# A change to a kernel

A Trainium2 kernel in Tile for eight cores. Each change is traced through the code before it is run; then its result is given, and at the end why.

## The inputs

From the reference program:

~~~python
kernel_name = 'mk_adaln_d1_jaxref_r4_19d30b'
~~~

The reference program's inputs, by name, type and shape, before any split over the cores:

~~~text
L0_attn_x: bfloat16 [1, 4096, 256]
L0_attn_W_attn: bfloat16 [256, 768]
L0_attn_W_proj: bfloat16 [256, 256]
L0_ffn_W: bfloat16 [256, 256]
L0_ffn_b: bfloat16 [256]
L0_ffn_lora_down: bfloat16 [4, 100]
L0_ffn_lora_up: bfloat16 [50, 4]
L0_ffn_down_aux: bfloat16 [100, 256]
L0_ffn_up_aux: bfloat16 [256, 50]
L0_c: bfloat16 [1, 256]
L0_wmod: bfloat16 [256, 1536]
~~~

## The kernel

This version passes the check below. Lines that stand in the diff are not repeated here, as marked.

~~~python
import math
import numpy as np
import concourse.bass as bass
# ... lines 4 to 9 stand in the diff
AF = mybir.ActivationFunctionType
OP = mybir.AluOpType
AX = mybir.AxisListType
GROUPS = [list(range(8))]
T, C, HD = 4096, 256, 16
NB = T // 128
NC = T // 512
SCALE = 0.25
SHIFT_RAW = 48.0 / SCALE
DEN_LIMIT = 1.0e37
def input_shard_spec():
    return {}
def kernel(tc: tile.TileContext, ins: dict, outs: list) -> None:
    nc = tc.nc
    out = outs[0]
    x = ins["L0_attn_x"]
    pid = nc.partition_id()
    import contextlib
    with contextlib.ExitStack() as es:
# ... lines 29 to 41 stand in the diff
        xv = x[0].rearrange("(b p) c -> p b c", p=128)
        wmod = const.tile([128, 2, 1536], BF, name="wmod")
        wmv = ins["L0_wmod"].rearrange("(k p) n -> p k n", p=128)
# ... lines 45 to 74 stand in the diff
                                fill=0.0, base=0, channel_multiplier=1)
        cmask = const.tile([128, 128], BF, name="cmask")
        nc.gpsimd.memset(cmask[:], 1.0)
        nc.gpsimd.affine_select(out=cmask[:], in_=cmask[:], pattern=[[1, 128]], compare_op=OP.is_ge,
                                fill=0.0, base=0, channel_multiplier=-1)
        mneg = const.tile([128, 128], BF, name="mneg")
        nc.gpsimd.memset(mneg[:], 0.0)
        nc.gpsimd.affine_select(out=mneg[:], in_=mneg[:], pattern=[[-1, 128]], compare_op=OP.is_ge,
                                fill=-1.0e30, base=0, channel_multiplier=1)
        onesh = const.tile([128, 2, 32], BF, name="onesh")
        nc.gpsimd.memset(onesh[:], 0.0)
        nc.gpsimd.memset(onesh[:, 0, 0:16], 1.0)
        nc.gpsimd.memset(onesh[:, 1, 16:32], 1.0)
        kbias = const.tile([128, 1], F32, name="kbias")
        krow = const.tile([128, 4], F32, name="krow")
        nc.gpsimd.memset(krow[:], 0.0)
        nc.gpsimd.affine_select(out=krow[:], in_=krow[:], pattern=[[-32, 4]], compare_op=OP.not_equal,
                                fill=1.0, base=-16, channel_multiplier=1)
        nc.vector.reduce_sum(kbias[:], krow[:], axis=AX.X)
        dt_tile = const.tile([128, 640], BF, name="dt")
        mp = [const.tile([128, 4, 128], BF, name=f"mp{i}") for i in range(2)]
        for t in mp:
            nc.gpsimd.memset(t[:], 0.0)
        vp = big.tile([128, NB, 64], BF, name="vp")
        nc.gpsimd.memset(vp[:], 0.0)
        dd = const.tile([128, 640], F32, name="dd")
        nc.gpsimd.iota(dd[:], pattern=[[1, 640]], base=-15, channel_multiplier=-1,
                       allow_small_or_imprecise_dtypes=True)
        u = const.tile([128, 640], F32, name="du")
        nc.vector.tensor_scalar(u[:], dd[:], 1e-9, 496.0, op0=OP.max, op1=OP.min)
        nc.scalar.activation(u[:], u[:], AF.Ln, scale=1.0 / 496.0)
        nc.scalar.activation(u[:], u[:], AF.Exp, scale=1.0 / math.e)
        nc.vector.tensor_scalar(u[:], u[:], -1.0, 1.0, op0=OP.mult, op1=OP.add)
        m1 = const.tile([128, 640], F32, name="dm1")
        nc.vector.tensor_scalar(m1[:], dd[:], 0.0, None, op0=OP.is_le)
        nc.vector.tensor_tensor(u[:], u[:], m1[:], op=OP.max)
        nc.vector.tensor_scalar(m1[:], dd[:], -15.0, None, op0=OP.is_ge)
        nc.vector.tensor_tensor(u[:], u[:], m1[:], op=OP.mult)
        nc.vector.tensor_scalar(m1[:], dd[:], 496.0, None, op0=OP.is_lt)
        nc.vector.tensor_tensor(dt_tile[:], u[:], m1[:], op=OP.mult)
        sg = const.tile([128, 2], F32, name="sg")
        nc.scalar.activation(sg[:], ccol[:], AF.Exp, scale=-1.0)
        nc.vector.tensor_scalar(sg[:], sg[:], 1.0, None, op0=OP.add)
        nc.vector.reciprocal(sg[:], sg[:])
        sl = const.tile([128, 2], F32, name="sl")
        nc.vector.tensor_tensor(sl[:], sg[:], ccol[:], op=OP.mult)
        s3 = const.tile([128, 2, 3], BF, name="s3")
        res = const.tile([128, 2], F32, name="res")
        nc.vector.tensor_copy(s3[:, :, 0], sl[:])
        nc.vector.tensor_tensor(res[:], sl[:], s3[:, :, 0], op=OP.subtract)
        nc.vector.tensor_copy(s3[:, :, 1], res[:])
        nc.vector.tensor_tensor(res[:], res[:], s3[:, :, 1], op=OP.subtract)
        nc.vector.tensor_copy(s3[:, :, 2], res[:])
        modp = prep_tile([128, 8, 3])
        for vi, v in enumerate((0, 1, 3, 4)):
            for cc in range(2):
                for k in range(2):
                    nc.tensor.matmul(modp[:, 2 * vi + cc, :], wmod[:, k, 256 * v + 128 * cc:256 * v + 128 * cc + 128],
                                     s3[:, k, :], start=(k == 0), stop=(k == 1))
        modc = const.tile([128, 4, 2], F32, name="modc")
        nc.vector.reduce_sum(modc[:].rearrange("p a b -> p (a b)"), modp[:], axis=AX.X)
        nc.vector.tensor_scalar(modc[:, 1::2, :], modc[:, 1::2, :], 1.0, None, op0=OP.add)
        sa_, ca_, sb_, cb_ = 0, 1, 2, 3
        wq = const.tile([128, 2, 128], BF, name="wq")
        wk = const.tile([128, 2, 128], BF, name="wk")
        nc.vector.memset(wq[:], 0.0)
        nc.vector.memset(wk[:], 0.0)
        for k in range(2):
            for t, w in ((0, wq), (1, wk)):
                for rep in range(2):
                    nc.vector.tensor_copy(
                        w[:, k, 64 * rep:64 * rep + 64].rearrange("p (h d) -> p h d", h=2)[:, :, 0:16],
                        wl[:, k, t, :].rearrange("p (h d) -> p h d", h=2))
# ... lines 148 to 182 stand in the diff
            mv = work.tile([128, 4, 2], F32, tag="mv", name="mv")
            for a in range(4):
# ... lines 185 to 195 stand in the diff
                    nc.tensor.transpose(tp[:, cc, 128 * a:128 * a + 128], xn[:, a, 128 * cc:128 * cc + 128], ident[:])
            for cc in range(2):
                if c < 2 and cc == 0:
                    nc.scalar.activation(hT[:, cc, 512 * c:512 * c + 512], tp[:, cc, :], AF.Identity,
                                         bias=modc[:, sa_, cc:cc + 1], scale=modc[:, ca_, cc:cc + 1])
# ... lines 201 to 211 stand in the diff
                    nc.tensor.matmul(v_[:, a, :], hT[:, k, 512 * c + 128 * a:512 * c + 128 * a + 128], wl[:, k, 2, :],
# ... lines 213 to 218 stand in the diff
                for a2 in range(4):
                    a = 4 * c + a2
                    kb = max(a - 1, 0)
                    g = 32 * h
                    nc.tensor.matmul(sp[:, a2, :], QT[g:g + 32, 128 * a:128 * a + 128],
                                     KT[g:g + 32, 128 * kb:128 * kb + 128], start=True, stop=(a != 0))
# ... lines 225 to 301 stand in the diff
            for a2 in range(4):
                a = 4 * c + a2
                nk = (a + 1) * 128
                for h in range(2):
                    parts = work.tile([128, 8], F32, tag="parts", name="parts")
                    g = 32 * h
                    nch = (nk + 511) // 512
                    for i in range(nch):
                        w = min(512, nk - 512 * i)
                        sp = prep_tile([128, 512])
                        lastp = i == nch - 1
                        nc.tensor.matmul(sp[:, 0:w], QT[g:g + 32, 128 * a:128 * a + 128],
                                         KT[g:g + 32, 512 * i:512 * i + w], start=True, stop=not lastp)
                        if lastp:
# ... lines 316 to 407 stand in the diff
            h2 = work.tile([128, 2, 128], BF, tag="h2", name="h2")
# ... lines 409 to 422 stand in the diff
~~~

## The check

Each version is built for the chip and then run in the instruction-level simulator with its race detector on. The run must end, and the outputs must be finite and agree with the reference within bounds. A version can fail by a data race, a semaphore race, a deadlock, NaN or inf, wrong values, a read of memory that it has not written, or a refusal by the build. The simulator fills memory that was never written with NaN and refuses most reads of bytes that still belong to an earlier tile. Tile gives a tile its slot at its first write; tiles of one tag take their slots in the order in which the code first writes them, while other ready work may be reordered; a deadlock over slots is found when the kernel is built.

## Change 1, to the kernel above

~~~diff
--- before.py
+++ after.py
@@ -4,6 +4,7 @@
 import concourse.tile as tile
 from concourse import mybir
 from concourse.kernels.custom_comms.mesh import tile_mesh_allgather_device, tile_mesh_alltoall_device
+ENG = mybir.EngineType
 F32 = mybir.dt.float32
 BF = mybir.dt.bfloat16
 I32 = mybir.dt.int32
@@ -29,13 +30,17 @@
         const = es.enter_context(tc.tile_pool(name="const", bufs=1))
         big = es.enter_context(tc.tile_pool(name="big", bufs=1))
         work = es.enter_context(tc.tile_pool(name="work", bufs=2))
-        ppool = es.enter_context(tc.tile_pool(name="ppool", bufs=3))
-        pdpool = es.enter_context(tc.tile_pool(name="pdpool", bufs=2))
-        spool = es.enter_context(tc.tile_pool(name="spsum", bufs=2, space=bass.MemoryType.PSUM))
+        ppool = es.enter_context(tc.tile_pool(name="ppool", bufs=6))
+        pdpool = es.enter_context(tc.tile_pool(name="pdpool", bufs=4))
+        spool = es.enter_context(tc.tile_pool(name="spsum", bufs=3, space=bass.MemoryType.PSUM))
         apool = es.enter_context(tc.tile_pool(name="apsum", bufs=1, space=bass.MemoryType.PSUM))
         prep = es.enter_context(tc.tile_pool(name="prep", bufs=1, space=bass.MemoryType.PSUM))
+        early = [True]
         def prep_tile(shape, dt=F32):
+            if early[0]:
+                return spool.tile(shape, dt, tag="S", name="prep")
             return prep.tile(shape, dt, tag="prep", name="prep")
+        nc.scalar.preload_act_table_set("natural_log_exp_and_others")
         ccol = const.tile([128, 2], BF, name="ccol")
         nc.sync.dma_start(out=ccol[:], in_=ins["L0_c"][0, :].rearrange("(k p) -> p k", p=128))
         xs = big.tile([128, NB, C], BF, name="xs")
@@ -45,30 +50,30 @@
         wl = const.tile([128, 2, 3, 32], BF, name="wl")
         wav = ins["L0_attn_W_attn"].rearrange("(k p) (t r c) -> p k t r c", p=128, t=3, r=8)
         nc.sync.dma_start(out=xs[:, 0:4, :], in_=xv[:, 0:4, :])
-        nc.scalar.dma_start(out=wmod[:, :, 0:512], in_=wmv[:, :, 0:512])
+        nc.sync.dma_start(out=wmod[:, :, 0:512], in_=wmv[:, :, 0:512])
         for k in range(2):
             nc.gpsimd.dma_start(out=wl[:, k], in_=wav[:, k, :, bass.ds(pid, 1), :])
         nc.sync.dma_start(out=xs[:, 4:8, :], in_=xv[:, 4:8, :])
-        nc.scalar.dma_start(out=wmod[:, :, 512:1536], in_=wmv[:, :, 512:1536])
+        nc.sync.dma_start(out=wmod[:, :, 512:1536], in_=wmv[:, :, 512:1536])
         for c in range(2, NC):
             nc.sync.dma_start(out=xs[:, 4 * c:4 * c + 4, :], in_=xv[:, 4 * c:4 * c + 4, :])
         xres = const.tile([128, 4, C], BF, name="xres")
         for p in range(4):
             nc.gpsimd.dma_start(out=xres[:, p, :], in_=x[0][bass.ds(pid * 128 + 1024 * p, 128), :])
         wp = const.tile([32, 8, C], BF, name="wp")
-        nc.scalar.dma_start(out=wp[:], in_=ins["L0_attn_W_proj"].rearrange("(r p) c -> p r c", p=32))
+        nc.sync.dma_start(out=wp[:], in_=ins["L0_attn_W_proj"].rearrange("(r p) c -> p r c", p=32))
         wf = const.tile([128, 2, C], BF, name="wf")
-        nc.scalar.dma_start(out=wf[:], in_=ins["L0_ffn_W"].rearrange("(k p) c -> p k c", p=128))
+        nc.sync.dma_start(out=wf[:], in_=ins["L0_ffn_W"].rearrange("(k p) c -> p k c", p=128))
         ld = const.tile([4, 100], BF, name="ld")
-        nc.scalar.dma_start(out=ld[:], in_=ins["L0_ffn_lora_down"][:, :])
+        nc.sync.dma_start(out=ld[:], in_=ins["L0_ffn_lora_down"][:, :])
         lu = const.tile([50, 4], BF, name="lu")
-        nc.scalar.dma_start(out=lu[:], in_=ins["L0_ffn_lora_up"][:, :])
+        nc.sync.dma_start(out=lu[:], in_=ins["L0_ffn_lora_up"][:, :])
         da = const.tile([100, C], BF, name="da")
-        nc.scalar.dma_start(out=da[:], in_=ins["L0_ffn_down_aux"][:, :])
+        nc.sync.dma_start(out=da[:], in_=ins["L0_ffn_down_aux"][:, :])
         ua = const.tile([128, 2, 50], BF, name="ua")
-        nc.scalar.dma_start(out=ua[:], in_=ins["L0_ffn_up_aux"].rearrange("(k p) c -> p k c", p=128))
+        nc.sync.dma_start(out=ua[:], in_=ins["L0_ffn_up_aux"].rearrange("(k p) c -> p k c", p=128))
         bB = const.tile([128, C], BF, name="bB")
-        nc.scalar.dma_start(out=bB[:], in_=ins["L0_ffn_b"].rearrange("(o c) -> o c", o=1).broadcast_to((128, C)))
+        nc.sync.dma_start(out=bB[:], in_=ins["L0_ffn_b"].rearrange("(o c) -> o c", o=1).broadcast_to((128, C)))
         ident = const.tile([128, 128], BF, name="ident")
         nc.gpsimd.memset(ident[:], 1.0)
         nc.gpsimd.affine_select(out=ident[:], in_=ident[:], pattern=[[-1, 128]], compare_op=OP.is_equal,
@@ -148,35 +153,32 @@
         hT = big.tile([128, 2, T], BF, name="hT")
         KT = big.tile([128, T], BF, name="KT")
         QT = big.tile([128, T], BF, name="QT")
-        Y = big.tile([32, 8, 4, 128], BF, name="Y")
-        dmax = const.tile([32, NC], F32, name="dmax")
-        def rstd_newton(var_ap, n, pool):
-            v = pool.tile([128, n], F32, tag="nv", name="nv")
-            y = pool.tile([128, n], F32, tag="ny", name="ny")
-            t = pool.tile([128, n], F32, tag="nt", name="nt")
-            nc.vector.tensor_scalar(v[:], var_ap, 1e-5, None, op0=OP.add)
-            nc.vector.tensor_scalar(y[:].bitcast(I32), v[:].bitcast(I32), 1, None, op0=OP.logical_shift_right)
-            nc.vector.tensor_scalar(y[:].bitcast(I32), y[:].bitcast(I32), -1.0, float(0x5F3759DF), op0=OP.mult, op1=OP.add)
-            for _ in range(3):
-                nc.vector.tensor_tensor(t[:], y[:], y[:], op=OP.mult)
-                nc.vector.scalar_tensor_tensor(t[:], t[:], -0.5, v[:], op0=OP.mult, op1=OP.mult)
-                nc.vector.scalar_tensor_tensor(y[:], t[:], 1.5, y[:], op0=OP.add, op1=OP.mult)
-            return y
+        dmax = const.tile([128, NC], F32, name="dmax")
+        eps = const.tile([128, 1], F32, name="eps")
+        nc.vector.memset(eps[:], 1e-5)
+        XF = C + 2
+        og = [const.tile([128, XF], BF, name=f"og{i}") for i in range(4)]
+        E = [big.tile([128, 8, XF], BF, name=f"E{i}") for i in range(4)]
+        def rstd_of(var_ap, n):
+            v = work.tile([128, n], F32, tag="nv", name="nv")
+            nc.scalar.activation(v[:], var_ap, AF.Ln, bias=eps[:])
+            nc.scalar.activation(v[:], v[:], AF.Exp, scale=-0.5)
+            return v
         def q_proj(c):
             qp = prep_tile([128, 512])
             for k in range(2):
                 nc.tensor.matmul(qp[:], wq[:, k, :], hT[:, k, 512 * c:512 * c + 512], start=(k == 0), stop=(k == 1))
             nc.vector.tensor_copy(QT[:, 512 * c:512 * c + 512], qp[:])
-        def place_max(c, mx, shift):
-            m = mp[c % 2]
-            ov = m[:].rearrange("p a (r h d) -> p a r h d", r=2, h=2)
+        def put_max(c, mx, shift):
+            ov = mp[c % 2][:].rearrange("p a (r h d) -> p a r h d", r=2, h=2)
             for rep in range(2):
                 nc.vector.tensor_scalar(ov[:, :, rep, :, 16], mx[:], -1.0, -shift, op0=OP.mult, op1=OP.add)
+        def place_max(c):
             qp = prep_tile([128, 512])
             for k in range(2):
                 nc.tensor.matmul(qp[:], wq[:, k, :], hT[:, k, 512 * c:512 * c + 512], start=(k == 0), stop=False)
             for a in range(4):
-                nc.tensor.matmul(qp[:, 128 * a:128 * a + 128], m[:, a, :], ident[:], start=False, stop=(a == 3))
+                nc.tensor.matmul(qp[:, 128 * a:128 * a + 128], mp[c % 2][:, a, :], ident[:], start=False, stop=(a == 3))
             nc.vector.tensor_copy(QT[:, 512 * c:512 * c + 512], qp[:])
         def prep_chunk(c):
             st = work.tile([128, 4, 6], F32, tag="st", name="st")
@@ -185,11 +187,22 @@
                 nc.vector.bn_stats(st[:, a, :], xs[:, 4 * c + a, :])
             for a in range(4):
                 nc.vector.bn_aggr(mv[:, a, :], st[:, a, :])
-            rs = rstd_newton(mv[:, :, 1], 4, work)
+            yield
+            rs = rstd_of(mv[:, :, 1], 4)
             xn = work.tile([128, 4, C], BF, tag="xn", name="xn")
-            for a in range(4):
-                nc.vector.tensor_scalar(xn[:, a, :], xs[:, 4 * c + a, :], mv[:, a, 0:1], rs[:, a:a + 1],
-                                        op0=OP.subtract, op1=OP.mult)
+            if c < 2:
+                for a in range(4):
+                    nc.vector.tensor_scalar(xn[:, a, :], xs[:, 4 * c + a, :], mv[:, a, 0:1], rs[:, a:a + 1],
+                                            op0=OP.subtract, op1=OP.mult)
+            else:
+                nmr = work.tile([128, 4], F32, tag="nmr", name="nmr")
+                nc.vector.scalar_tensor_tensor(nmr[:], mv[:, :, 0], -1.0, rs[:], op0=OP.mult, op1=OP.mult)
+                for a in range(4):
+                    nc.gpsimd.tensor_scalar(xn[:, a, :], xs[:, 4 * c + a, :], rs[:, a:a + 1], nmr[:, a:a + 1],
+                                            op0=OP.mult, op1=OP.add)
+                yield
+                yield
+            yield
             tp = prep_tile([128, 2, 512], BF)
             for cc in range(2):
                 for a in range(4):
@@ -201,11 +214,17 @@
                 else:
                     nc.vector.tensor_scalar(hT[:, cc, 512 * c:512 * c + 512], tp[:, cc, :],
                                             modc[:, ca_, cc:cc + 1], modc[:, sa_, cc:cc + 1], op0=OP.mult, op1=OP.add)
+            yield
             kp = prep_tile([128, 512])
             for k in range(2):
                 nc.tensor.matmul(kp[:], wk[:, k, :], hT[:, k, 512 * c:512 * c + 512], start=(k == 0), stop=(k == 1))
-            nc.vector.tensor_scalar(KT[:, 512 * c:512 * c + 512], kp[:], kbias[:], None, op0=OP.add)
+            if c < 2:
+                nc.scalar.activation(KT[:, 512 * c:512 * c + 512], kp[:], AF.Identity, bias=kbias[:])
+            else:
+                nc.vector.tensor_scalar(KT[:, 512 * c:512 * c + 512], kp[:], kbias[:], None, op0=OP.add)
+            yield
             q_proj(c)
+            yield
             v_ = prep_tile([128, 4, 32])
             for a in range(4):
                 for k in range(2):
@@ -213,6 +232,7 @@
                                      start=(k == 0), stop=(k == 1))
             nc.vector.tensor_copy(vp[:, 4 * c:4 * c + 4, :].rearrange("p a (h d) -> p a h d", h=4)[:, :, 0:4:3, :],
                                   v_[:].rearrange("p a (h d) -> p a h d", h=2))
+            yield
             mx = work.tile([128, 4, 2], F32, tag="mx", name="mx")
             for h in range(2):
                 sp = prep_tile([128, 4, 128])
@@ -225,77 +245,136 @@
                     if a == 0:
                         nc.tensor.matmul(sp[:, a2, :], ident[:], mneg[:], start=False, stop=True)
                 nc.vector.reduce_max(mx[:, :, h], sp[:], axis=AX.X)
-            place_max(c, mx, SHIFT_RAW)
-        def units_of(c):
-            banks = []
+                if h == 0:
+                    yield
+            put_max(c, mx, SHIFT_RAW)
+            yield
+            place_max(c)
+            yield
+        def tiles_of(c):
             d = 4 * c
-            for h in range(2):
-                banks.append([(d, h, 0, 512, 0)])
-            for h in range(2):
-                banks.append([(d + 1, h, 128, 384, 0), (d + 3, h, 384, 128, 384)])
-            for h in range(2):
-                banks.append([(d + 2, h, 256, 256, 0)])
-            for b in range(d - 1, -1, -1):
-                for h in range(2):
-                    banks.append([(b, h, 0, 512, 0)])
-            return banks
-        def attn_chunk(c):
-            banks = units_of(c)
-            acc = apool.tile([64, 512], F32, tag="acc", name="acc")
-            nband = min(4 * c, 4)
-            last_bank = len(banks) - 1
-            n_y = 8 + 2 * nband
-            y_seen = 0
-            den_total = sum(len(bk) for bk in banks)
-            den_seen = 0
-            groups6 = [banks[i:i + 6] for i in range(0, len(banks), 6)]
-            for grp in groups6:
-                P = ppool.tile([128, 6, 512], BF, tag="P", name="P")
-                for half in range(0, len(grp), 3):
-                    tri = grp[half:half + 3]
-                    S = spool.tile([128, 3, 512], F32, tag="S", name="S")
-                    for j, bank in enumerate(tri):
-                        for (b, h, q0, w, col) in bank:
-                            g = 32 * h + 64 * (b % 2)
-                            nc.tensor.matmul(S[:, j, col:col + w], KT[g:g + 32, 128 * b:128 * b + 128],
-                                             QT[g:g + 32, 512 * c + q0:512 * c + 512] if w + q0 == 512 else
-                                             QT[g:g + 32, 512 * c + q0:512 * c + q0 + w],
-                                             start=True, stop=True)
-                    widths = [sum(u[3] for u in bank) for bank in tri]
-                    j = 0
-                    while j < len(tri):
-                        j2 = j
-                        while j2 + 1 < len(tri) and widths[j2 + 1] == widths[j]:
-                            j2 += 1
-                        nc.scalar.activation(P[:, half + j:half + j2 + 1, 0:widths[j]], S[:, j:j2 + 1, 0:widths[j]],
-                                             AF.Exp, scale=SCALE)
-                        j = j2 + 1
-                PD = None
-                for j, bank in enumerate(grp):
-                    for (b, h, q0, w, col) in bank:
-                        diag = b >= 4 * c
-                        if diag:
-                            nc.vector.tensor_tensor(P[:, j, col:col + 128], P[:, j, col:col + 128], cmask[:], op=OP.mult)
-                        nc.tensor.matmul(acc[0:32, q0:q0 + w], onesh[:, h, :], P[:, j, col:col + w],
-                                         start=(den_seen == 0), stop=(den_seen == den_total - 1))
-                        den_seen += 1
-                        off = 512 * c + q0 - 128 * b
-                        wb = min(w, 640 - off)
-                        if wb > 0:
-                            if PD is None:
-                                PD = pdpool.tile([128, 6, 512], BF, tag="PD", name="PD")
-                            nc.vector.tensor_tensor(PD[:, j, col:col + wb], P[:, j, col:col + wb],
-                                                    dt_tile[:, off:off + wb], op=OP.mult)
-                            y_seen += 1
-                            nc.tensor.matmul(acc[32:64, q0:q0 + wb],
-                                             vp[:, b, 32 * h:32 * h + 32], PD[:, j, col:col + wb],
-                                             start=(y_seen == 1), stop=(y_seen == n_y))
-            nc.vector.reduce_max(dmax[:, c:c + 1], acc[0:32, :], axis=AX.X)
-            rc = work.tile([32, 512], F32, tag="rc", name="rc")
-            nc.vector.reciprocal(rc[:], acc[0:32, :])
-            s0 = 4 * (c % 2)
-            nc.vector.tensor_tensor(Y[:, s0:s0 + 4, c // 2, :], acc[32:64, :].rearrange("p (s j) -> p s j", s=4),
-                                    rc[:].rearrange("p (s j) -> p s j", s=4), op=OP.mult)
+            res = [[(d, 0, 512, 0)], [(d + 1, 128, 384, 0), (d + 3, 384, 128, 384)], [(d + 2, 256, 256, 0)]]
+            res += [[(b, 0, 512, 0)] for b in range(d - 1, -1, -1)]
+            return res
+        class Tile_:
+            pass
+        def attention(chunks, bg, on_chunk_end):
+            tl = []
+            for c in chunks:
+                units = tiles_of(c)
+                for i, u in enumerate(units):
+                    t = Tile_()
+                    t.c, t.i, t.u, t.last = c, i, u, i == len(units) - 1
+                    t.w = sum(x[2] for x in u)
+                    tl.append(t)
+                nden, ny = [0] * 4, [0] * 4
+                for t in tl[-len(units):]:
+                    t.den, t.y = [], []
+                    for h in range(2):
+                        for (b, q0, w, col) in t.u:
+                            off = 512 * c + q0 - 128 * b
+                            wb = max(0, min(w, 640 - off))
+                            for i in range(w // 128):
+                                sb = q0 // 128 + i
+                                t.den.append([sb, h, col + 128 * i, nden[sb] == 0, False])
+                                nden[sb] += 1
+                            for i in range(wb // 128):
+                                sb = q0 // 128 + i
+                                t.y.append([sb, h, col + 128 * i, b, ny[sb] == 0, False])
+                                ny[sb] += 1
+                for key in ("den", "y"):
+                    seen = set()
+                    for t in reversed(tl[-len(units):]):
+                        for e in reversed(getattr(t, key)):
+                            if e[0] not in seen:
+                                seen.add(e[0])
+                                e[-1] = True
+            n = len(tl)
+            accs = {}
+            def qk(t):
+                t.S = spool.tile([128, 2, 512], F32, tag="S", name="S")
+                for (b, q0, w, col) in t.u:
+                    for h in range(2):
+                        g = 32 * h
+                        nc.tensor.matmul(t.S[:, h, col:col + w], KT[g:g + 32, 128 * b:128 * b + 128],
+                                         QT[g:g + 32, 512 * t.c + q0:512 * t.c + q0 + w], start=True, stop=True)
+            def exp(t):
+                t.P = ppool.tile([128, 2, 512], BF, tag="P", name="P")
+                nc.scalar.activation(t.P[:, :, 0:t.w], t.S[:, :, 0:t.w], AF.Exp, scale=SCALE)
+            def select(t):
+                for (b, q0, w, col) in t.u:
+                    if b >= 4 * t.c:
+                        nc.gpsimd.affine_select(out=t.P[:, :, col:col + 128], in_=t.P[:, :, col:col + 128],
+                                                pattern=[[0, 2], [1, 128]], compare_op=OP.is_ge, fill=0.0, base=0,
+                                                channel_multiplier=-1)
+            def decay(t):
+                if not t.y:
+                    return
+                t.PD = pdpool.tile([128, 2, 512], BF, tag="PD", name="PD")
+                for (b, q0, w, col) in t.u:
+                    off = 512 * t.c + q0 - 128 * b
+                    wb = max(0, min(w, 640 - off))
+                    if wb:
+                        nc.vector.tensor_tensor(t.PD[:, :, col:col + wb], t.P[:, :, col:col + wb],
+                                                dt_tile[:, off:off + wb].unsqueeze(1).broadcast_to((128, 2, wb)), op=OP.mult)
+            def den(t):
+                if t.c not in accs:
+                    accs[t.c] = apool.tile([128, 2, 128], F32, tag="acc", name="acc")
+                for (sb, h, col, st, sp) in t.den:
+                    nc.tensor.matmul(accs[t.c][32 * sb:32 * sb + 32, 0, :], onesh[:, h, :], t.P[:, h, col:col + 128],
+                                     start=st, stop=sp)
+            def yv(t):
+                for (sb, h, col, b, st, sp) in t.y:
+                    nc.tensor.matmul(accs[t.c][32 * sb:32 * sb + 32, 1, :], vp[:, b, 32 * h:32 * h + 32],
+                                     t.PD[:, h, col:col + 128], start=st, stop=sp)
+            def finish(c):
+                acc = accs[c]
+                ds = work.tile([128, 128], F32, tag="ds", name="ds")
+                ys = work.tile([128, 128], F32, tag="ys", name="ys")
+                nc.vector.tensor_copy(ds[:], acc[:, 0, :])
+                nc.vector.tensor_copy(ys[:], acc[:, 1, :])
+                nc.vector.reduce_max(dmax[:, c:c + 1], ds[:], axis=AX.X)
+                nc.vector.reciprocal(ds[:], ds[:])
+                for i in range(4):
+                    nc.vector.tensor_tensor(Y[c // 2][:, 4 * (c % 2) + i, :], ys[32 * i:32 * i + 32, :],
+                                            ds[32 * i:32 * i + 32, :], op=OP.mult)
+            LA = 2
+            for t in range(-LA, n + 4):
+                if 0 <= t < n:
+                    exp(tl[t])
+                if 0 <= t + LA < n:
+                    if tl[t + LA].i == 0:
+                        bg.need(tl[t + LA].c)
+                    qk(tl[t + LA])
+                if 0 <= t < n:
+                    select(tl[t])
+                if 0 <= t - 2 < n:
+                    den(tl[t - 2])
+                if 0 <= t - 3 < n:
+                    yv(tl[t - 3])
+                    if tl[t - 3].last:
+                        finish(tl[t - 3].c)
+                        on_chunk_end(tl[t - 3].c)
+                bg.step()
+                if 0 <= t - 1 < n:
+                    decay(tl[t - 1])
+        class Background:
+            def __init__(self):
+                self.q = []
+            def add(self, gen, key=None):
+                self.q.append((gen, key))
+            def step(self):
+                if self.q:
+                    try:
+                        next(self.q[0][0])
+                    except StopIteration:
+                        self.q.pop(0)
+            def need(self, key):
+                while any(k == key for _, k in self.q):
+                    self.step()
+            def drain(self):
+                while self.q:
+                    self.step()
         def true_max_chunk(c):
             q_proj(c)
             mx = work.tile([128, 4, 2], F32, tag="mx", name="mx")
@@ -316,92 +395,88 @@
                             nc.tensor.matmul(sp[:, w - 128:w], ident[:], mneg[:], start=False, stop=True)
                         nc.vector.reduce_max(parts[:, i:i + 1], sp[:, 0:w], axis=AX.X)
                     nc.vector.reduce_max(mx[:, a2, h:h + 1], parts[:, 0:nch], axis=AX.X)
-            place_max(c, mx, 0.0)
-        prep_chunk(0)
-        prep_chunk(1)
-        for c in range(NC):
-            attn_chunk(c)
-            if c + 2 < NC:
-                prep_chunk(c + 2)
-        bad = const.tile([32, NC], F32, name="bad")
-        nc.vector.tensor_scalar(bad[:], dmax[:], DEN_LIMIT, None, op0=OP.is_gt)
-        badr = const.tile([32, 1], BF, name="badr")
-        nc.vector.reduce_max(badr[:], bad[:], axis=AX.X)
-        fp = prep_tile([1, 1])
-        nc.tensor.matmul(fp[:], badr[:], cmask[0:32, 127:128], start=True, stop=True)
-        flag = const.tile([1, 1], I32, name="flag")
-        nc.vector.tensor_copy(flag[:], fp[:])
-        fv = nc.values_load(flag[0:1, 0:1], min_val=0, max_val=32) if hasattr(nc, "values_load") else nc.value_load(flag[0:1, 0:1])
-        with tc.If(fv > 0):
-            for c in range(NC):
-                true_max_chunk(c)
-                attn_chunk(c)
+            put_max(c, mx, 0.0)
+            place_max(c)
+        Y = [big.tile([32, 8, 128], BF, name=f"Y{p}") for p in range(4)]
+        YR = [big.tile([32, 8, 128], BF, name=f"YR{p}") for p in range(4)]
         gB = const.tile([128, 2, C], F32, name="gB")
-        for gi, v in enumerate((2, 5)):
-            gp = prep_tile([128, C])
-            n = 0
+        wpg = const.tile([32, 8, C], BF, name="wpg")
+        biasB = const.tile([128, C], F32, name="biasB")
+        weT = const.tile([128, 2, C], BF, name="weT")
+        def weights():
+            for gi, v in enumerate((2, 5)):
+                gp = prep_tile([128, C])
+                n = 0
+                for k in range(2):
+                    for t in range(3):
+                        nc.tensor.matmul(gp[:], s3[:, k, t:t + 1].broadcast_to((128, 128)),
+                                         wmod[:, k, 256 * v:256 * v + 256], start=(n == 0), stop=(n == 5))
+                        n += 1
+                sgn = work.tile([128, C], F32, tag="sgn", name="sgn")
+                ab = work.tile([128, C], F32, tag="ab", name="ab")
+                nc.vector.tensor_scalar(sgn[:], gp[:], 0.0, 2.0, op0=OP.is_ge, op1=OP.mult)
+                nc.vector.tensor_scalar(sgn[:], sgn[:], -1.0, None, op0=OP.add)
+                nc.vector.tensor_tensor(ab[:], gp[:], sgn[:], op=OP.mult)
+                nc.vector.scalar_tensor_tensor(gB[:, gi, :], ab[:], 0.25, sgn[:], op0=OP.max, op1=OP.mult)
+                yield
+            nc.vector.tensor_tensor(biasB[:], bB[:], gB[:, 1, :], op=OP.mult)
+            for r in range(0, 8, 2):
+                nc.gpsimd.tensor_tensor(wpg[:, r:r + 2, :], wp[:, r:r + 2, :],
+                                        gB[0:32, 0:1, :].broadcast_to((32, 2, C)), op=OP.mult)
+                yield
+            ldT = const.tile([100, 4], BF, name="ldT")
+            t_ = prep_tile([100, 4], BF)
+            nc.tensor.transpose(t_[:], ld[:], ident[0:4, 0:4])
+            nc.vector.tensor_copy(ldT[:], t_[:])
+            yield
+            luT = const.tile([4, 50], BF, name="luT")
+            t_ = prep_tile([4, 50], BF)
+            nc.tensor.transpose(t_[:], lu[:], ident[0:50, 0:50])
+            nc.vector.tensor_copy(luT[:], t_[:])
+            yield
+            uaT = const.tile([50, C], BF, name="uaT")
+            t_ = prep_tile([50, C], BF)
             for k in range(2):
-                for t in range(3):
-                    nc.tensor.matmul(gp[:], s3[:, k, t:t + 1].broadcast_to((128, 128)), wmod[:, k, 256 * v:256 * v + 256],
-                                     start=(n == 0), stop=(n == 5))
-                    n += 1
-            sgn = work.tile([128, C], F32, tag="sgn", name="sgn")
-            nc.vector.tensor_scalar(sgn[:], gp[:], 0.0, 2.0, op0=OP.is_ge, op1=OP.mult)
-            nc.vector.tensor_scalar(sgn[:], sgn[:], -1.0, None, op0=OP.add)
-            ab = work.tile([128, C], F32, tag="ab", name="ab")
-            nc.vector.tensor_tensor(ab[:], gp[:], sgn[:], op=OP.mult)
-            nc.vector.scalar_tensor_tensor(gB[:, gi, :], ab[:], 0.25, sgn[:], op0=OP.max, op1=OP.mult)
-        wpg = const.tile([32, 8, C], BF, name="wpg")
-        nc.vector.tensor_tensor(wpg[:], wp[:], gB[0:32, 0:1, :].broadcast_to((32, 8, C)), op=OP.mult)
-        biasB = const.tile([128, C], F32, name="biasB")
-        nc.vector.tensor_tensor(biasB[:], bB[:], gB[:, 1, :], op=OP.mult)
-        ldT = const.tile([100, 4], BF, name="ldT")
-        t_ = prep_tile([100, 4], BF)
-        nc.tensor.transpose(t_[:], ld[:], ident[0:4, 0:4])
-        nc.vector.tensor_copy(ldT[:], t_[:])
-        luT = const.tile([4, 50], BF, name="luT")
-        t_ = prep_tile([4, 50], BF)
-        nc.tensor.transpose(t_[:], lu[:], ident[0:50, 0:50])
-        nc.vector.tensor_copy(luT[:], t_[:])
-        uaT = const.tile([50, C], BF, name="uaT")
-        t_ = prep_tile([50, C], BF)
-        for k in range(2):
-            nc.tensor.transpose(t_[:, 128 * k:128 * k + 128], ua[:, k, :], ident[:])
-        nc.vector.tensor_copy(uaT[:], t_[:])
-        t1p = prep_tile([4, C])
-        nc.tensor.matmul(t1p[:], ldT[:], da[:], start=True, stop=True)
-        t1 = const.tile([4, C], BF, name="t1")
-        nc.vector.tensor_copy(t1[:], t1p[:])
-        t2p = prep_tile([50, C])
-        nc.tensor.matmul(t2p[:], luT[:], t1[:], start=True, stop=True)
-        t2 = const.tile([50, C], BF, name="t2")
-        nc.vector.tensor_copy(t2[:], t2p[:])
-        weT = const.tile([128, 2, C], BF, name="weT")
-        for k in range(2):
-            wps = prep_tile([128, C])
-            nc.tensor.matmul(wps[:], t2[:, 128 * k:128 * k + 128], uaT[:], start=True, stop=False)
-            for k2 in range(2):
-                nc.tensor.matmul(wps[:, 128 * k2:128 * k2 + 128], wf[:, k2, 128 * k:128 * k + 128], ident[:],
-                                 start=False, stop=(k2 == 1))
-            nc.vector.tensor_tensor(weT[:, k, :], wps[:], gB[:, 1, :], op=OP.mult)
-        YR = big.tile([32, 8, 4, 128], BF, name="YR")
-        tile_mesh_alltoall_device(tc, YR[:].rearrange("p r a j -> p r (a j)"), Y[:].rearrange("p r a j -> p r (a j)"),
-                                  replica_groups=GROUPS)
-        og = big.tile([128, 4, C], BF, name="og")
-        for p in range(4):
-            xp = spool.tile([128, C], F32, tag="S", name="xp")
+                nc.tensor.transpose(t_[:, 128 * k:128 * k + 128], ua[:, k, :], ident[:])
+            nc.vector.tensor_copy(uaT[:], t_[:])
+            yield
+            t1p = prep_tile([4, C])
+            nc.tensor.matmul(t1p[:], ldT[:], da[:], start=True, stop=True)
+            t1 = const.tile([4, C], BF, name="t1")
+            nc.vector.tensor_copy(t1[:], t1p[:])
+            yield
+            t2p = prep_tile([50, C])
+            nc.tensor.matmul(t2p[:], luT[:], t1[:], start=True, stop=True)
+            t2 = const.tile([50, C], BF, name="t2")
+            nc.vector.tensor_copy(t2[:], t2p[:])
+            yield
+            for k in range(2):
+                wps = prep_tile([128, C])
+                nc.tensor.matmul(wps[:], t2[:, 128 * k:128 * k + 128], uaT[:], start=True, stop=False)
+                for k2 in range(2):
+                    nc.tensor.matmul(wps[:, 128 * k2:128 * k2 + 128], wf[:, k2, 128 * k:128 * k + 128], ident[:],
+                                     start=False, stop=(k2 == 1))
+                nc.vector.tensor_tensor(weT[:, k, :], wps[:], gB[:, 1, :], op=OP.mult)
+                yield
+        def exchange(p):
+            tile_mesh_alltoall_device(tc, YR[p][:], Y[p][:], replica_groups=GROUPS)
+        def epilogue(p):
+            xp = prep_tile([128, C])
             for r in range(8):
-                nc.tensor.matmul(xp[:], YR[:, r, p, :], wpg[:, r, :], start=(r == 0), stop=False)
+                nc.tensor.matmul(xp[:], YR[p][:, r, :], wpg[:, r, :], start=(r == 0), stop=False)
             nc.tensor.matmul(xp[:], ident[:], xres[:, p, :], start=False, stop=True)
             st = work.tile([128, 6], F32, tag="st2", name="st2")
             mv = work.tile([128, 2], F32, tag="mv2", name="mv2")
             nc.vector.bn_stats(st[:], xp[:])
             nc.vector.bn_aggr(mv[:], st[:])
-            rs = rstd_newton(mv[:, 1:2], 1, work)
+            yield
+            rs = rstd_of(mv[:, 1:2], 1)
+            yield
             xn = work.tile([128, C], BF, tag="xn2", name="xn2")
             nc.vector.tensor_scalar(xn[:], xp[:], mv[:, 0:1], rs[:], op0=OP.subtract, op1=OP.mult)
             x1b = work.tile([128, C], F32, tag="x1b", name="x1b")
             nc.vector.tensor_tensor(x1b[:], xp[:], biasB[:], op=OP.add)
+            yield
             tp = prep_tile([128, 2, 128], BF)
             for cc in range(2):
                 nc.tensor.transpose(tp[:, cc, :], xn[:, 128 * cc:128 * cc + 128], ident[:])
@@ -409,14 +484,64 @@
             for cc in range(2):
                 nc.vector.tensor_scalar(h2[:, cc, :], tp[:, cc, :], modc[:, cb_, cc:cc + 1], modc[:, sb_, cc:cc + 1],
                                         op0=OP.mult, op1=OP.add)
-            fo = spool.tile([128, C], F32, tag="S", name="fo")
+            yield
+            fo = prep_tile([128, C])
             for cc in range(2):
                 nc.tensor.matmul(fo[:], h2[:, cc, :], weT[:, cc, :], start=(cc == 0), stop=(cc == 1))
-            nc.vector.tensor_tensor(og[:, p, :], fo[:], x1b[:], op=OP.add)
-        E = big.tile([128, 8, 4, C], BF, name="E")
-        tile_mesh_allgather_device(tc, E[:].rearrange("p r a c -> p r (a c)"), og[:].rearrange("p a c -> p (a c)"),
-                                   "R p f -> S p R f", replica_groups=GROUPS)
+            nc.vector.tensor_tensor(og[p][:, 0:C], fo[:], x1b[:], op=OP.add)
+            if p == 3:
+                bad = work.tile([128, NC], F32, tag="bad", name="bad")
+                nc.vector.tensor_scalar(bad[:], dmax[:], DEN_LIMIT, None, op0=OP.is_gt)
+                nc.vector.reduce_max(og[p][:, C:C + 1], bad[:], axis=AX.X)
+            yield
         ov = out[0].rearrange("(a r j) c -> j r a c", a=4, r=8)
-        engs = [nc.sync, nc.scalar, nc.sync, nc.scalar]
-        for p in range(4):
-            engs[p].dma_start(out=ov[:, :, p, :], in_=E[:, :, p, :])
+        def gather(p):
+            w = XF if p == 3 else C
+            tile_mesh_allgather_device(tc, E[p][:, :, 0:w], og[p][:, 0:w], "R p f -> S p R f", replica_groups=GROUPS)
+            nc.sync.dma_start(out=ov[:, 0:4, p, :], in_=E[p][:, 0:4, 0:C])
+            nc.sync.dma_start(out=ov[:, 4:8, p, :], in_=E[p][:, 4:8, 0:C])
+        def piece(p):
+            yield from epilogue(p)
+            gather(p)
+        for t in og:
+            nc.vector.memset(t[:, C:XF], 0.0)
+        bg = Background()
+        with tc.manual_schedule(engines={ENG.PE, ENG.Activation, ENG.DVE, ENG.Pool}):
+            for c in range(2):
+                for _ in prep_chunk(c):
+                    pass
+            early[0] = False
+            def on_end(c):
+                if c % 2 == 1:
+                    exchange(c // 2)
+                    if c < NC - 1:
+                        bg.add(piece(c // 2))
+            bg.add(prep_chunk(2), 2)
+            bg.add(prep_chunk(3), 3)
+            bg.add(prep_chunk(4), 4)
+            bg.add(weights())
+            for c in range(5, NC):
+                bg.add(prep_chunk(c), c)
+            attention(range(NC), bg, on_end)
+            bg.drain()
+            early[0] = True
+            for _ in epilogue(3):
+                pass
+            gather(3)
+        fl = const.tile([128, 1], BF, name="fl")
+        nc.vector.reduce_max(fl[:], E[3][:, :, C], axis=AX.X)
+        fp = prep_tile([1, 1])
+        nc.tensor.matmul(fp[:], fl[:], cmask[:, 127:128], start=True, stop=True)
+        flag = const.tile([1, 1], I32, name="flag")
+        nc.vector.tensor_copy(flag[:], fp[:])
+        fv = nc.values_load(flag[0:1, 0:1], min_val=0, max_val=128)
+        with tc.If(fv > 0):
+            early[0] = False
+            for c in range(NC):
+                true_max_chunk(c)
+            attention(range(NC), Background(), lambda c: None)
+            for p in range(4):
+                exchange(p)
+                for _ in epilogue(p):
+                    pass
+                gather(p)
~~~

### Trace

1. Hunks in order, no judgement.
 - Header: adds `ENG = mybir.EngineType`.
 - Pools: `ppool` 3→6, `pdpool` 2→4, `spool` 2→3; `prep_tile` draws from tag "S" while `early[0]` is set; a table preload is added.
 - Loads: the `nc.scalar` DMAs move to `nc.sync`.
 - Setup: `Y`, `rstd_newton` go; `dmax` is [128, NC]; `eps`, four `og`, four `E` of width XF=258, and `rstd_of` (Ln, Exp) arrive.
 - `place_max` splits into `put_max` and `place_max`; `prep_chunk` becomes a generator and normalizes on Pool for c>=2.
 - `attn_chunk` becomes a software-pipelined `attention` with S [128,2,512] and `acc` [128,2,128].
 - The epilogue, weights, four all-to-alls, four gathers and the fallback are restructured under `tc.manual_schedule`.

2. PSUM space. `S` is 2·512·4 = 4096 B, two banks, times 3 slots = 6 banks. `acc` is 1024 B, padded to one bank. `prep` is at most 2048 B, one bank. The sum is 8 banks of 8, so it fits exactly.

3. SBUF space. The four `E` take 4·8·258·2 = 16512 B, the old one 16384 B. The new `P` slots are 6·2·512·2 = 12288 B, against 3·6·512·2 = 18432 B before. The new `PD` slots are 8192 B, against 12288 B. There is no meaningful growth.

4. Names and moved reads. `Y`, `YR`, `gB`, `weT` are created before `attention` is called, so the closures find them. `og[p][:, C:XF]` is set by `nc.vector.memset(t[:, C:XF], 0.0)`, and for p==3 column C is overwritten by `reduce_max`. `gather(3)` moves w=258 columns, so the read of `E[3][:, :, C]` has a writer. `eps` is memset before the first Ln. Ln and Exp share the set that is preloaded, per the Trainium skill's ScalarE: Activation LUTs page.

5. S slots. Does qk run ahead of its slots? At t=-2 `qk(tl[0])`, at t=-1 `qk(tl[1])`, at t=0 `exp(tl[0])` and then `qk(tl[2])`: three live tiles, three slots. At t=1 `exp(tl[1])` precedes `qk(tl[3])`, whose slot was tile 0's, last read by `exp(tl[0])`. A middle trip t has the same shape. This closes because `exp(tl[t - 1])` stands one trip before `qk(tl[t + 2])`, which takes its slot.

6. P and PD slots. P(t) is written at t and last read by `den` at t+2; decay reads it at t+1. Three are live out of six. PD(t) is written at the end of iteration t+1 and read by `yv` at t+3, so at most three are live out of four. No stall cycle arises here.

7. Prep slot. Only the queue head's generator is advanced by `step`. In `epilogue`, `xp` lives across yields, but `x1b`, its last reader, precedes `tp = prep_tile(...)`. In `prep_chunk` each prep tile's read is coded before the next prep tile is taken. The single prep slot is released in code order.

8. `acc` slot, one buffer (`apsum`, `bufs=1`). The question is whether chunk c+1's first write comes before chunk c's last access. Chunk 0 has d=0, so `tiles_of(0)` gives three tiles, indexes 0, 1, 2; chunk 1 begins at index 3. The loop runs `den(tl[t - 2])` before `yv(tl[t - 3])`.
 - t=2: `den(tl[0])` takes acc 0.
 - t=3: `den(tl[1])`, `yv(tl[0])`.
 - t=4: `den(tl[2])`, `yv(tl[1])`.
 - t=5: `den(tl[3])`: here `t.c not in accs` holds for c=1, so `accs[1] = apool.tile(...)` and its matmuls are coded first. Only then come `yv(tl[2])` and `finish(0)`, both on acc 0.

9. Is `yv(tl[2])` empty, which would soften this? Tile 2 of chunk 0 is (b=2, q0=256, w=256): off = 256−256 = 0 and wb = 256, so it has two sub-blocks for each of two heads, four real matmuls into acc 0. The first write of acc 1 needs the single slot; the slot is released only after `finish(0)` has read acc 0, and `finish(0)` needs `yv(tl[2])`. That matmul sits behind `den(tl[3])` on PE. PE is listed in `tc.manual_schedule(engines={ENG.PE, ...})`, which by its name keeps code order on that engine. The cycle is PE `den(tl[3])` → release of acc 0 → DVE `finish(0)` → PE `yv(tl[2])` → behind `den(tl[3])`.

10. The same at chunk 1: its last tile is b=0 with off=512, wb=min(512,128)=128, nonempty, so the cycle would recur. From chunk 2 on, off is at least 1024, `yv` is empty, and only DVE reads remain; those chunks would pass. Chunk 0 is enough. If the scheduler still lifted `yv(tl[2])` ahead, the cycle would open.

11. `acc` accumulation flags. Den writes `[32*sb, 0, :]` and y writes `[32*sb, 1, :]`: the same quadrant and the same 2 KiB bank. The Trainium skill's PSUM page states that a start matmul clears the written bits of the whole bank in its quadrants, and that two open groups there cannot both use it. At t=3 `yv(tl[0])` issues start for sb 0..3, clearing den's bits. At t=4 `den(tl[2])` with start=False then overwrites columns 0..127 for sb 2 and 3. For sb=2 of chunk 0, den keeps only block 2 and loses blocks 0 and 1: query row 256 would divide by a single key's weight. That is a second fault, giving wrong finite values on a chip if the kernel is built.

12. Finish operands. `ys[32*i:...]` and `ds[32*i:...]` start in the same quadrant; `Y` is written at partitions 0..31. The copies take one PSUM input each. Legal.

13. Pool operands. The new `nc.gpsimd.tensor_scalar`, `tensor_tensor` and `affine_select` take `xs`, `wp`, `gB`, `P`, all SBUF. None touches PSUM, which Pool cannot reach.

14. Fallback. All `true_max_chunk` calls precede the second `attention`, whose empty Background makes `need` trivial. `finish` rewrites Y before each exchange. That pass repeats the acc order of step 8 as well.

15. Weighing. Two faults stand: the slot cycle on `acc` at t=5, and the cleared den bits. The cycle is met while building, before any value is computed, and it holds given code order on PE; the written-bit fault is the fallback if that order is loosened. The forecast is a deadlock over the `acc` slot, reported by the build.

Verdict before the run: it deadlocks (chance of passing: 6 in 100).

### Result

The version deadlocked.

~~~text
concourse.bass_interp.DeadlockException: Deadlock detected!
Tile acc_557 (needed by I-558, InstMatmult from kernel.py::324) is waiting for a slot of tag 'acc' (without tag= or offset=, a tile's tag is its name) of pool 'apsum' (bufs=1); all of that tag's slots are held by acc_475.
If the tiles on a line above must be live at the same time, raise bufs= for their tag or give some of them another tag.
Core 0, ins I-559, InstMatmult from kernel.py::324 deadlocked waiting for instruction I-558, InstMatmult from kernel.py::324 to start in instruction I-559
Core 0, ins I-560, InstMatmult from kernel.py::324 deadlocked waiting for instruction I-559, InstMatmult from kernel.py::324 to start in instruction I-560
Core 0, ins I-562, InstMatmult from kernel.py::324 deadlocked waiting for instruction I-561, InstMatmult from kernels/tile_own_0
~~~

## Trying a fix

Step 9 found it: `acc_557`, needed by I-558, is `accs[1]`, and `acc_475` is `accs[0]`, holding the one slot. The repair tried here codes `yv` and `finish` before the next chunk's `den`. Step 11's clearing by y's start flag is mended too.

~~~diff
--- before.py
+++ after.py
@@ -327,5 +327,5 @@
                 for (sb, h, col, b, st, sp) in t.y:
                     nc.tensor.matmul(accs[t.c][32 * sb:32 * sb + 32, 1, :], vp[:, b, 32 * h:32 * h + 32],
-                                     t.PD[:, h, col:col + 128], start=st, stop=sp)
+                                     t.PD[:, h, col:col + 128], start=False, stop=sp)
             def finish(c):
                 acc = accs[c]
@@ -349,6 +349,4 @@
                 if 0 <= t < n:
                     select(tl[t])
-                if 0 <= t - 2 < n:
-                    den(tl[t - 2])
                 if 0 <= t - 3 < n:
                     yv(tl[t - 3])
@@ -356,4 +354,6 @@
                         finish(tl[t - 3].c)
                         on_chunk_end(tl[t - 3].c)
+                if 0 <= t - 2 < n:
+                    den(tl[t - 2])
                 bg.step()
                 if 0 <= t - 1 < n:
~~~

At t=5 `yv(tl[2])` and `finish(0)` now precede `den(tl[3])`, so one `acc` slot suffices. Each chunk's first tile starts den in all four quadrants, one iteration before its `yv`; that clears y's bits, so y's first matmul overwrites with start=False. PSUM stays at 8 banks. The risks are a refusal of the unstarted y group and a hidden fault in the four exchanges and gathers, which never ran. Chance of passing: 72 in 100.

The patched version stopped with an error in the simulator.

~~~text
concourse.bass_interp.WorkerFailure: Worker process crashed during simulation: 1 (exit code 1), 2 (exit code 1), 3 (exit code 1), 4 (exit code 1), 5 (exit code 1), 6 (exit code 1), 7 (exit code 1), 8 (exit code 1)
Worker 1 raised RuntimeError: I-504: start=False matmul into acc_475 outside an open accumulation group in that PSUM bank (none started, already stopped, or the data belongs to another group): missing start=True?
(The other workers' errors are in this exception's `raised`, and on stderr.)
~~~

### A second try, on top of the first

The slot deadlock is gone; the first try's y flag fell short. I-504 is a start=False matmul into `acc_475`, chunk 0's `acc`, outside an open group. It is likely y's first, in `yv(tl[0])`: for sb=0 chunk 0 has only key block 0, so den's last entry, h=1 of tile 0, already carries stop=True at t=2, and `yv` comes at t=3. Den also never wrote columns 128 to 255, so its group may not cover them. Change 1 set this off by putting both sums in one bank and quadrant. The repair tried here keeps one group open over both halves from before the first den until after the last matmul. A zero matmul over all of `acc` opens it, a second closes it in `finish`, and all between only accumulate; separate banks would exceed the 8.

~~~diff
--- before.py
+++ after.py
@@ -157,4 +157,6 @@
         eps = const.tile([128, 1], F32, name="eps")
         nc.vector.memset(eps[:], 1e-5)
+        zacc = const.tile([128, 256], BF, name="zacc")
+        nc.vector.memset(zacc[:], 0.0)
         XF = C + 2
         og = [const.tile([128, XF], BF, name=f"og{i}") for i in range(4)]
@@ -321,13 +323,17 @@
                 if t.c not in accs:
                     accs[t.c] = apool.tile([128, 2, 128], F32, tag="acc", name="acc")
+                    nc.tensor.matmul(accs[t.c][:].rearrange("p a j -> p (a j)"), zacc[:, 0:128], zacc[:],
+                                     start=True, stop=False)
                 for (sb, h, col, st, sp) in t.den:
                     nc.tensor.matmul(accs[t.c][32 * sb:32 * sb + 32, 0, :], onesh[:, h, :], t.P[:, h, col:col + 128],
-                                     start=st, stop=sp)
+                                     start=False, stop=False)
             def yv(t):
                 for (sb, h, col, b, st, sp) in t.y:
                     nc.tensor.matmul(accs[t.c][32 * sb:32 * sb + 32, 1, :], vp[:, b, 32 * h:32 * h + 32],
-                                     t.PD[:, h, col:col + 128], start=False, stop=sp)
+                                     t.PD[:, h, col:col + 128], start=False, stop=False)
             def finish(c):
                 acc = accs[c]
+                nc.tensor.matmul(acc[:].rearrange("p a j -> p (a j)"), zacc[:, 0:128], zacc[:],
+                                 start=False, stop=True)
                 ds = work.tile([128, 128], F32, tag="ds", name="ds")
                 ys = work.tile([128, 128], F32, tag="ys", name="ys")
~~~

The opening matmul covers 128 partitions and 256 columns, so every den and y matmul finds its bits set and its group open, and adds to zero. The closing one adds zero and is coded on PE after the last `yv` and before the next chunk's `den`, so one slot still serves. `zacc` costs 512 B a partition and no bank. What remains is a fault in the exchanges, gathers or fallback, which have not yet been shown to finish. Chance of passing: 76 in 100.

The patched version passed the check.

The pass bears out the second patch as a whole; its zero matmuls, changed flags and `zacc` were not tested apart, nor whether the fallback branch ran, and the patched version was not run on a chip. The first try's run got past the build, which finds slot deadlocks, so the reordering alone removes the slot wait. The patch cures both faults and keeps the pipelining. It spends two added matmuls per chunk, and the computed `st` and `sp` flags are now unused.

## Why change 1 failed

The deciding rule comes from the code and the first message: a tile's first write needs a free slot, and PE kept code order. In the kernel before change 1, `attn_chunk` coded its `acc` reads at its end, before the next call took the tile.

The runs showed a second matter. By the Trainium skill's PSUM page, a start matmul clears the written bits of its whole bank in the quadrants it writes, and a matmul without start overwrites where the bit is clear. On a chip the stop flag changes nothing, so the first try's y flag would give the right sums there. What the second try adds therefore only meets the simulator's rule on groups; the reordering and the y flag of the first try are what a chip needs.

The simulator asks for more of the matmuls here: one with start=False must fall in an accumulation group that is still open. The start=False on y's first matmul came from the first try, not from change 1, which gave y its own start flags; change 1 made the two sums share a bank and quadrant. Before the change, den wrote `acc[0:32]` and y wrote `acc[32:64]`, two different quadrants, so each sum kept its own bits and its own group.

On a chip. The build stops while the instructions are being ordered, so no program exists and nothing reaches a chip.

The trace in hindsight. Steps 8 and 9 decided it: the order at t=5 and the nonempty `yv(tl[2])`. Both hold. Step 1 is false in one point: the fallback stands after the `with tc.manual_schedule` block, not under it. Step 4's "before the first Ln" holds only for the first Ln that takes `eps`; the Ln on `u` is coded earlier and takes none. Neither slip touches the forecast. Step 9 inferred PE code order from the name `manual_schedule`; that the build deadlocked, with `yv(tl[2])` not lifted ahead of `den(tl[3])`, bears that out.

Step 11's second fault, cleared den bits, was never run in its own form: the build stopped first, and the first try took away y's start flags along with the deadlock. The rule on the bits supports it. The patched version lacks it, since no start matmul into an `acc` tile comes between its opening zero matmul and its closing one.

To carry over. When a loop is software-pipelined over tiles of a one-slot tag on an engine kept in code order, write out the iterations at a chunk boundary. Check that nothing on that engine that the old tile's release needs, directly or through another engine, is coded after the new tile's first write. Reads on another engine may be coded later if they wait for nothing behind that write, as from chunk 2 on in step 10. Where two sums share a bank and quadrant, check also that no start flag of one clears bits that the other still adds on, and that each matmul with start=False that the simulator's rule on groups covers falls in an open group; one group over both sums meets both.
